# A change to a kernel

A Trainium2 kernel in raw Bass. Each change is traced through the code before it is run; then its result is given, and at the end why.

## The inputs

From the reference program:

~~~python
kernel_name = 'mk_seq_postln_d1_jaxref_r8_45ca34'
_drawn_inputs = setup_inputs
def setup_inputs(seed: int=0):
    np.random.seed(seed)
    _w = jnp.asarray
    def _L0_attn_setup():
        import jax, jax.numpy as jnp
        import numpy as np
        D_MODEL = 128
        NUM_HEADS = 16
        D_HEAD = D_MODEL // NUM_HEADS
        LAMBDA_INIT = 0.8
        EPS = 1e-05
        B, N = (4, 128)
        key = jax.random.key(seed)
        ks = jax.random.split(key, 10)
        w_scale = 1.0 / np.sqrt(D_MODEL)
        d2 = 2 * D_HEAD * NUM_HEADS
        return {'X': jax.random.normal(ks[0], (B, N, D_MODEL), jnp.float32), 'Wq': jax.random.normal(ks[1], (d2, D_MODEL), jnp.float32) * w_scale, 'Wk': jax.random.normal(ks[2], (d2, D_MODEL), jnp.float32) * w_scale, 'Wv': jax.random.normal(ks[3], (d2, D_MODEL), jnp.float32) * w_scale, 'Wo': jax.random.normal(ks[4], (D_MODEL, d2), jnp.float32) * w_scale, 'lq1': jax.random.normal(ks[5], (NUM_HEADS, D_HEAD), jnp.float32), 'lk1': jax.random.normal(ks[6], (NUM_HEADS, D_HEAD), jnp.float32), 'lq2': jax.random.normal(ks[7], (NUM_HEADS, D_HEAD), jnp.float32), 'lk2': jax.random.normal(ks[8], (NUM_HEADS, D_HEAD), jnp.float32), 'rms_scale': jnp.ones((2 * D_HEAD,), jnp.float32)}
    _L0_attn_in = _L0_attn_setup()
    def _L0_ffn_setup():
        import jax, jax.numpy as jnp
        import numpy as np
        key = jax.random.key(seed)
        k0, k1, k2, k3 = jax.random.split(key, 4)
        B, S, D, F, E = (8, 256, 128, 256, 8)
        x = jax.random.normal(k0, (B, S, D), dtype=jnp.float32)
        Wg = jax.random.normal(k1, (D, E), dtype=jnp.float32) * 0.02
        W1 = jax.random.normal(k2, (E, D, F), dtype=jnp.float32) * 0.02
        W2 = jax.random.normal(k3, (E, F, D), dtype=jnp.float32) * 0.02
        return {'x': x, 'Wg': Wg, 'W1': W1, 'W2': W2}
    _L0_ffn_in = _L0_ffn_setup()
    _d = {'L0_attn_X': _L0_attn_in['X'], 'L0_attn_Wq': _L0_attn_in['Wq'], 'L0_attn_Wk': _L0_attn_in['Wk'], 'L0_attn_Wv': _L0_attn_in['Wv'], 'L0_attn_Wo': _L0_attn_in['Wo'], 'L0_attn_lq1': _L0_attn_in['lq1'], 'L0_attn_lk1': _L0_attn_in['lk1'], 'L0_attn_lq2': _L0_attn_in['lq2'], 'L0_attn_lk2': _L0_attn_in['lk2'], 'L0_attn_rms_scale': _L0_attn_in['rms_scale'], 'L0_ffn_Wg': _L0_ffn_in['Wg'], 'L0_ffn_W1': _L0_ffn_in['W1'], 'L0_ffn_W2': _L0_ffn_in['W2']}
    _x0 = _d['L0_attn_X']
    _d['L0_attn_X'] = jax.random.normal(jax.random.fold_in(jax.random.key(seed), 1), (2, 1024, 128), dtype=_x0.dtype)
    del _x0
    return _d
def setup_inputs(seed=0):
    import zlib
    import numpy as np
    out = dict(_drawn_inputs(seed))
    spreads = {'L0_attn_rms_scale': (1.0, 0.2)}
    factors = {'L0_ffn_Wg': 8.0, 'L0_ffn_W1': 8.0, 'L0_ffn_W2': 8.0}
    for name, (base, spread) in spreads.items():
        noise = np.random.default_rng([zlib.crc32(name.encode()), seed]).standard_normal(out[name].shape)
        drawn = base * np.exp(spread * noise) if base else spread * noise
        out[name] = jnp.asarray(drawn.astype(out[name].dtype))
    for name, factor in factors.items():
        out[name] = (out[name] * factor).astype(out[name].dtype)
    return out
~~~

## The kernel

This version passes the check below. Parts that the changes do not touch are left out, as marked.

~~~python
from contextlib import ExitStack
import concourse.bass as bass
from concourse import mybir
ALU = mybir.AluOpType
ACT = mybir.ActivationFunctionType
AX = mybir.AxisListType
F32 = mybir.dt.float32
BF16 = mybir.dt.bfloat16
I32 = mybir.dt.int32
B, N, D = 2, 1024, 128
H, DH = 16, 8
E, F = 8, 256
T = B * N
CAP = T // E
LAMBDA_INIT, EPS = 0.8, 1e-5
SCALE = float(DH) ** -0.5
P = 128
BANK = 512
NT = N // P
TT = T // P
MAPS = 4
GB = 2 * H // MAPS
G = B * GB
ROWS = 9 * DH
SROWS = ROWS + 2
NBUF = 3
NRING = 4
NRING_B = 3
NSLOT = 6
COLS = 4
MAX_TILES = [7, 6, 4, 5, 0, 3, 1, 2]
FIRST_TILES = [3, 0, 1, 2, 7, 6, 4, 5]
SHIFT_LAG = 6
PIECE = 256
LEAD, LAG = 0.3, 0.26
FAR = 1 << 40
def spans(lo, hi):
    out = []
    while lo < hi:
        end = min(hi, (lo // BANK + 1) * BANK)
        out.append((lo, end))
        lo = end
    return out
LOAD_INC = 6 * 16
N_SMALL = P // (2 * DH) + 9
N_QK = B * 2 * 2 * 2
N_FIRST_QK = 4
N_EARLY_QK = 5
N_PROJ = N_QK + TT
PROJ_BANKS = 4
PROJ_FIRST = 9
PROJ_EVERY = 2
PROJ_ORDER = list(range(PROJ_FIRST)) + [i + d for i in range(PROJ_FIRST, N_QK) for d in (0, N_QK - PROJ_FIRST)] + list(range(2 * N_QK - PROJ_FIRST, N_PROJ))
STORED = [range(N_FIRST_QK), range(N_FIRST_QK, 6), range(6, 11), range(11, N_QK)]
SLOT_STORES = {1: 1, 2: 2, 4: 3}
WARM = 9
N_BITS = 30
SEARCH = N_BITS // 2
QUADS = TT // 4
HALF_Q = QUADS // B
N_HID = E * 2 * QUADS
Y_SOON = 3
Y_BLOCKS = [(4 * q, 4 * q + 4) for q in range(QUADS - 1)] + [(TT - 4, TT - 1), (TT - 1, TT)]
Y_UNITS = [(j, e) for j in range(len(Y_BLOCKS)) for e in range(E)]
Y_BANKS = [3, 4, 0, 5, 6, 7]
def max_units(tiles):
    out = []
    for i in tiles:
        for n, (a, z) in enumerate(spans(0, P * (i + 1))):
            maps = max(1, 1 << (BANK // (z - a)).bit_length() - 1)
            out += [(i, n, c, c + min(maps, MAPS), a, z) for c in range(0, MAPS, min(maps, MAPS))]
    return out
def holds_diagonal(unit):
    return unit[-1] > P * unit[0]
TILES = [(0, s) for s in range(NT // 2)] + [(1, s) for s in range(NT)]
NTILE = len(TILES)
def tile_span(j):
    half, s = TILES[j]
    return max(P * s, BANK * half), BANK * (half + 1)
def masked(j):
    return tile_span(j)[0] == P * TILES[j][1]
def tile_of(unit):
    return TILES.index((unit[3] // BANK, unit[0]))
def score_units(j):
    a, z = tile_span(j)
    maps = min(MAPS, max(1, 1 << (BANK // (z - a)).bit_length() - 1))
    return [(TILES[j][1], c, c + maps, a, z) for c in range(0, MAPS, maps)]
def pieces(j):
    a, z = tile_span(j)
    step_by = PIECE if TILES[j][1] else BANK
    return [(lo, min(lo + step_by, z)) for lo in range(a, z, step_by)]
def width(unit):
    return (unit[-1] - unit[-2]) * (unit[-3] - unit[-4])
MAX_ITEMS = [max_units(MAX_TILES if g else FIRST_TILES) for g in range(G)]
N_SCORE = [len(score_units(j)) for j in range(NTILE)]
# ... lines 96 to 132 left out
    def dense_step():
        nonlocal dve
        name, q = steps.pop(0)
        dve = max(dve, now + fill) + {"heads": 1300, "project": 2150, "x1": 650, "logits": 250}[name]
        dense_at[name, q] = dve + 100
        if (name, q) == ("project", HALF_Q - 1):
            dve += 2500
            for k in range(HALF_Q):
                dve += 1250
                dense_at["normal", k] = dve + 100
    def dense_ready():
        name, q = steps[0]
        if name == "heads":
            return dense_at.get(("heads", q - 1) if q else ("begin", 0), FAR)
        if name == "project":
            return max(dense_at["heads", q], dense_at["project", q - 1] if q else 0)
        return dense_at["normal" if name == "x1" else "x1", q]
# ... lines 150 to 164 left out
    def after_mask():
        nonlocal pool
        if stages and stages[0][0] <= pool:
            _, g, k = stages.pop(0)
            pool += (1060, 850, 735)[k]
            pool_order.append(("norm", g, k))
            if k < 2:
                stages.insert(0, (pool + 100, g, k + 1))
# ... lines 173 to 193 left out
    def flush_copies(start):
        nonlocal act
        while copies and copies[0][0] <= start:
            at, g, half = copies.pop(0)
            act = max(act, at) + 477
            act_order.append(("copy", g, half))
            copied[g, half] = act + 130
            if half:
                outs.extend([(act + 130 + wake, g, 0), (act + 130 + wake, g, 1)])
# ... lines 203 to 295 left out
PE_ORDER, DVE_ORDER, ACT_ORDER, POOL_ORDER = plan()
A_PLACE, A_LAST, B_THROUGH, B_OUT = {}, {}, {}, {}
# ... lines 298 to 320 left out
def build(nc, X, XT, WqT, WkT, WvT, WoT, lq1, lk1, lq2, lk2, rms, Wg, W1, W2, c_ident, c_causal, c_same, c_before,
          c_weight, c_step, out):
    parts_dram = nc.dram_tensor("parts", (2, 3, G * MAPS * DH, N), BF16).ap()
    first_dram = nc.dram_tensor("first", (3, 2, 2, MAPS * DH, BANK), BF16).ap()
    ctx = ExitStack()
    with ctx:
        def sb(name, shape, dt=F32):
            return ctx.enter_context(nc.sbuf_tensor(name, shape, dt))
        def sem(name):
            return ctx.enter_context(nc.semaphore(name))
        x_tok = sb("x_tok", [P, TT, D])
        xT = sb("xT", [P, T])
# ... lines 333 to 341 left out
        before = sb("before", [P, P])
# ... lines 343 to 354 left out
        def operand(whole, first, g, rows, c, a, z):
            if g:
                return whole[g % NBUF][0:rows, c, a:z]
            at = (a // BANK * MAPS + c) * BANK
            return first[0:rows, at + a % BANK:at + a % BANK + z - a]
        p_at = NBUF * nq
        probs = [arena[:, p_at + k * nq // 2:p_at + (k + 1) * nq // 2].rearrange("p (c n) -> p c n", c=MAPS) for k in range(NSLOT)]
        group_sb = a_b[:, 2 * nq:2 * nq + 3 * BANK].rearrange("p (r n) -> p r n", r=3)
# ... lines 363 to 366 left out
        rest = sb("rest", [P, 2, BANK])
# ... lines 368 to 415 left out
        width = GB * NT * 2 * 2 * DH
        sq_at, tok_at, oct_at = (2048, v_at), (NBUF * 2048 + 2048, v_at + width), (2 * 2048, late_at)
        o_tok = [arena[:, at:at + width].rearrange("p (t g h d) -> p t g h d", t=NT, g=GB, h=2) for at in tok_at]
        ocT = [arena[:, at:at + width].rearrange("p (q t a n) -> p q t a n", q=HALF_Q, t=4, a=2) for at in oct_at]
        y = o_all[:, 0:8, :, :, :].rearrange("p g t h d -> p (g t h d)").rearrange("p (t d) -> p t d", d=D)
        bank = [ctx.enter_context(nc.psum_tensor(f"bank{i}", [P, BANK], F32)) for i in range(8)]
        ring_a, ring_b, pv = bank[0:4], bank[4:7], bank[7]
        s_x = sem("s_x")
        s_wk = sem("s_wk")
        s_xrest = sem("s_xrest")
        s_warm = sem("s_warm")
        s_first = [sem(f"s_first{r}") for r in range(3)]
        s_half = [sem(f"s_half{h}") for h in range(2)]
        s_nlam = sem("s_nlam")
        s_x2 = sem("s_x2")
        s_masks = sem("s_masks")
        s_lam = sem("s_lam")
        s_w = sem("s_w")
        s_const = sem("s_const")
        s_pool_const = sem("s_pool_const")
        s_proj = sem("s_proj")
        s_gproj = sem("s_gproj")
        s_hi = sem("s_hi")
        s_rest = sem("s_rest")
        s_mid = sem("s_mid")
        s_lo = sem("s_lo")
        s_block = sem("s_block")
        s_brest = sem("s_brest")
# ... lines 444 to 482 left out
        s_selt = sem("s_selt")
        s_sel = sem("s_sel")
        s_gate = sem("s_gate")
        s_hid = sem("s_hid")
        s_gelu = sem("s_gelu")
        s_y = sem("s_y")
        s_yacc = sem("s_yacc")
        s_var = sem("s_var")
        s_std = sem("s_std")
        s_final = sem("s_final")
        s_out = sem("s_out")
        block = ctx.enter_context(nc.Block())
        def proj_bank(i):
            return bank[NRING + PROJ_ORDER.index(i) % PROJ_BANKS]
        def heads_bank(q):
            return 3 if q == 3 else 0
        def project_bank(q):
            return 0 if q == 3 else 2
        def x1_bank(q):
            return q % HALF_Q + q // HALF_Q
        def logits_bank(q):
            return 2 + q // HALF_Q
        def first_q_rows(h, r):
            rows, at, width, part = slice(3 * r * DH, 3 * (r + 1) * DH), h * MAPS * BANK, MAPS * BANK, 4 * MAPS * DH * BANK
            src = bass.AP(first_dram.tensor, r * part + h * DH * width, [[width, DH], [0, 3], [1, width]])
            return first_q[rows, at:at + width], src
        def first_k_rows(h, r):
            rows, at, width, part = slice(3 * r * DH, 3 * (r + 1) * DH), h * MAPS * BANK, MAPS * BANK, 4 * MAPS * DH * BANK
            src = bass.AP(first_dram.tensor, (2 + h) * DH * width, [[width, DH], [part, 3], [1, width]])
            return first_k[rows, at:at + width], src
        @block.sync
        def _(sp):
            sp.dma_start(xT[:, 0:BANK], XT[:, 0:BANK]).then_inc(s_x, 16)
            sp.dma_start(wq[:, :], WqT).then_inc(s_x, 16)
            sp.dma_start(xT[:, BANK:N], XT[:, BANK:N]).then_inc(s_xrest, 16)
            sp.wait_ge(s_x, 16 * 2)
            sp.dma_start(xT[:, N:T], XT[:, N:T]).then_inc(s_x2, 16)
            sp.dma_start(wv[:, :], WvT).then_inc(s_x2, 16)
            sp.dma_start(causal[:, BANK - P:BANK], c_causal).then_inc(s_masks, 16)
            sp.dma_start(ident[:, :], c_ident).then_inc(s_masks, 16)
            def store_first(r):
                sp.dma_start(first_dram[r].rearrange("q h f n -> (q h f) n"), group_sb[:, r, :]).then_inc(s_first[r], 16)
            def store(u):
                b, half, t0, qk = u // 8, u // 4 % 2, u // 2 % 2 * BANK, u % 2
                p0 = MAPS * DH if u < N_FIRST_QK else 0
                f0 = (2 * b + half) * P
                sp.dma_start(parts_dram[qk, :, f0 + p0:f0 + P, t0:t0 + BANK].rearrange("r p n -> p r n"),
                             part_sb[u][p0:P, :, :]).then_inc(s_stored[[u in x for x in STORED].index(True)], 16)
            def load(g):
                buf, row, group, part = g % NBUF, MAPS * N, MAPS * DH * N, G * MAPS * DH * N
                for r in range(3):
                    rows = slice(3 * r * DH, 3 * (r + 1) * DH)
                    q_src = bass.AP(parts_dram.tensor, g * group + r * part, [[row, DH], [0, 3], [1, row]])
                    k_src = bass.AP(parts_dram.tensor, g * group + 3 * part, [[row, DH], [part, 3], [1, row]])
                    sp.dma_start(q_op[buf][rows, :, :].rearrange("p c n -> p (c n)"), q_src).then_inc(s_load[buf], 16)
                    sp.dma_start(k_op[buf][rows, :, :].rearrange("p c n -> p (c n)"), k_src).then_inc(s_load[buf], 16)
            def shift(g):
                sp.wait_ge(s_afree, A_PLACE["shift", g] + 1)
                for r in range(2):
                    sp.dma_start(a_b[ROWS + r:ROWS + r + 1, g % NBUF * nq:(g % NBUF + 1) * nq].rearrange("a (x q) -> a x q", q=P),
                                 mT[r * MAPS * NT:(r + 1) * MAPS * NT, :]).then_inc(s_shift, 16)
            for r, done in enumerate((s_hi, s_mid, s_lo)):
                sp.wait_ge(done, 1)
                store_first(r)
            sp.wait_ge(s_pool_const, 1)
            for r in range(2):
                sp.wait_ge(s_first[r], 16)
                sp.dma_start(*first_q_rows(0, r)).then_inc(s_half[0], 16)
            sp.wait_ge(s_first[2], 16)
            for r in range(3):
                sp.dma_start(*first_k_rows(0, r)).then_inc(s_half[0], 16)
            sp.dma_start(*first_q_rows(0, 2)).then_inc(s_half[0], 16)
            for r in range(3):
                sp.dma_start(*first_q_rows(1, r)).then_inc(s_half[1], 16)
                sp.dma_start(*first_k_rows(1, r)).then_inc(s_half[1], 16)
            for m, v in enumerate((lq1, lk1, lq2, lk2)):
                sp.dma_start(lvec[:, m, :, :].rearrange("p h d -> p (h d)"),
                             v.rearrange("(a h) d -> a (h d)", a=1).partition_broadcast(P)).then_inc(s_lam, 16)
            for u in range(N_EARLY_QK):
                sp.wait_ge(s_lo, u + 2)
                store(u)
            sp.wait_ge(s_stored[0], 16 * len(STORED[0]))
            load(1)
            for u in range(N_EARLY_QK, N_QK):
                sp.wait_ge(s_blo, u - N_EARLY_QK + 1)
                store(u)
            shift(0)
            load(2)
            for k in range(1, len(STORED)):
                sp.wait_ge(s_stored[k], 16 * len(STORED[k]))
            small = [(rmscol[2 * DH * r:2 * DH * (r + 1), :], rms.rearrange("(n a) -> n a", a=1)) for r in range(P // (2 * DH))]
            small += [(same[:, :], c_same), (before[:, :], c_before),
# ... lines 575 to 583 left out
            for g in range(2, G):
# ... lines 585 to 587 left out
                shift(g)
            for j, (t0, t1) in enumerate(Y_BLOCKS):
                sp.wait_ge(s_final, j + 1)
                b, n0 = t0 // NT, t0 % NT * P
                sp.dma_start(out[b, n0:n0 + (t1 - t0) * P, :].rearrange("(t p) d -> p t d", p=P),
                             y[:, t0:t1, :]).then_inc(s_out, 16)
            sp.wait_ge(s_out, 16 * len(Y_BLOCKS))
        @block.gpsimd
        def _(pool):
            nc.gpsimd.memset(arena[64:P, NBUF * nq // 2:NBUF * nq].bitcast(I32), 0x3F803F80).then_inc(s_pool_const, 1)
            pool.wait_ge(s_pool_const, 1)
            nc.gpsimd.memset(v_grp[:, :, :, :, :], 0.0).then_inc(s_pool_const, 1)
            pool.wait_ge(s_pool_const, 2)
            nc.gpsimd.memset(v_grp[:, :, :, :, 2 * DH:2 * DH + 1], 1.0).then_inc(s_pool_const, 1)
            for e in range(E):
                nc.gpsimd.memset(order[:, e:e + 1], float(E - e)).then_inc(s_pool_const, 1)
            pool.wait_ge(s_pool_const, 3)
            def block_low(k):
                pool.wait_ge(s_bmid, k + 1)
                nc.gpsimd.tensor_tensor(out=part_sb[N_EARLY_QK + k][:, 2, :], in0=block_sb[:, k % 6, :],
                                        in1=part_sb[N_EARLY_QK + k][:, 1, :], op=ALU.subtract).then_inc(s_blo, 1)
            for k in range(N_QK - N_EARLY_QK):
                pool.wait_ge(s_block, k + 1)
                nc.gpsimd.tensor_tensor(out=block_sb[:, k % 6, :], in0=block_sb[:, k % 6, :],
                                        in1=part_sb[N_EARLY_QK + k][:, 0, :], op=ALU.subtract).then_inc(s_brest, 1)
                if k >= 1:
                    block_low(k - 1)
            block_low(N_QK - N_EARLY_QK - 1)
            pool.wait_ge(s_vcopy, TT)
            nc.gpsimd.tensor_copy(v_grp[:, 0, :, :, 0:2 * DH], v_all[:, 0, :, :, :]).then_inc(s_vgrp, 1)
            def waited(s, value):
                pool.wait_ge(s, value)
                pool.sem_inc(s_seen, 1)
            def over_sums(g):
                if g:
                    waited(s_ochain, 3 * g)
                waited(s_rinv, g + 1)
                nc.gpsimd.tensor_tensor(out=o_norm[:, :, :, :].rearrange("p t c d -> p (t c) d"),
                                        in0=o_tr[:, :, :, 0:2 * DH].rearrange("p t c d -> p (t c) d"),
                                        in1=rinv[:, :, :].rearrange("p t c -> p (t c)").unsqueeze(2).broadcast_to([P, NT * MAPS, 2 * DH]),
                                        op=ALU.mult).then_inc(s_ochain, 1)
            def weigh_second(g):
                waited(s_ochain, 3 * g + 1)
                if g == 0:
                    waited(s_nlam, 4)
                pool.sem_inc(s_ouse, 1)
                lam = nlam[:, g, :]
                for h in range(2):
                    last = nc.gpsimd.tensor_tensor(out=o_two[:, :, h, :], in0=o_norm[:, :, 2 * h + 1, :],
                                                   in1=lam[:, h:h + 1].unsqueeze(1).broadcast_to([P, NT, 2 * DH]), op=ALU.mult)
                last.then_inc(s_ochain, 1)
            def add_maps(g):
                waited(s_ochain, 3 * g + 2)
                nc.gpsimd.tensor_tensor(out=o_all[:, 1 + g, :, :, :], in0=o_norm[:, :, 0:MAPS:2, :],
                                        in1=o_two[:, :, :, :], op=ALU.add).then_inc(s_ochain, 1)
            for kind, g, what in POOL_ORDER:
                if kind == "mask":
                    slot = (g * NTILE + what) % NSLOT
                    waited(s_bfree, B_THROUGH[g, what])
                    nc.gpsimd.affine_select(out=probs[slot][:, :, 0:P], in_=probs[slot][:, :, 0:P], compare_op=ALU.is_ge,
                                            fill=0.0, base=0, pattern=[[0, MAPS], [1, P]],
                                            channel_multiplier=-1).then_inc(s_mask, 1)
                elif kind == "values":
                    nc.gpsimd.tensor_copy(v_grp[:, g % NBUF, :, :, 0:2 * DH].rearrange("p h t d -> p (h t) d"),
                                          v_all[:, g, :, :, :].rearrange("p h t d -> p (h t) d")).then_inc(s_vgrp, 1)
                else:
                    (over_sums, weigh_second, add_maps)[what](g)
        @block.scalar
        def _(act):
            nc.scalar.dma_start(wk[:, :], WkT).then_inc(s_wk, 16)
            def early(k):
                return (group_sb, bank[1]) if k == 0 else (part_sb[k - 1], proj_bank(k - 1))
            def mid(k):
                act.wait_ge(s_rest, k + 1)
                nc.scalar.activation(early(k)[0][:, 1, :], rest[:, k % 2, :], ACT.Copy).then_inc(s_mid, 1)
            for k in range(1 + N_EARLY_QK):
                if k:
                    act.wait_ge(s_proj, k)
                else:
                    act.wait_ge(s_gproj, 1)
                nc.scalar.activation(early(k)[0][:, 0, :], early(k)[1][:, :], ACT.Copy).then_inc(s_hi, 1)
                if k >= 1:
                    mid(k - 1)
            mid(N_EARLY_QK)
            def block_mid(k):
                act.wait_ge(s_brest, k + 1)
                nc.scalar.activation(part_sb[N_EARLY_QK + k][:, 1, :], block_sb[:, k % 6, :], ACT.Copy).then_inc(s_bmid, 1)
            def copy_values(t):
                act.wait_ge(s_vproj, t + 1)
                b, i = t // NT, t % NT
                nc.scalar.activation(v_all[:, b * GB:(b + 1) * GB, :, i, :],
                                     proj_bank(N_QK + t)[:, 0:2 * DH * H].rearrange("p (g h d) -> p g h d", g=GB, h=2),
                                     ACT.Copy).then_inc(s_vcopy, 1)
            for u in range(N_EARLY_QK, N_QK):
                k = u - N_EARLY_QK
                act.wait_ge(s_proj, u + 1)
                if k >= 6:
                    act.wait_ge(s_blo, k - 5)
                nc.scalar.activation(block_sb[:, k % 6, :], proj_bank(u)[:, :], ACT.Copy)
                nc.scalar.activation(part_sb[u][:, 0, :], proj_bank(u)[:, :], ACT.Copy).then_inc(s_block, 1)
                if u >= PROJ_FIRST:
                    copy_values(u - PROJ_FIRST)
                if k >= 1:
                    block_mid(k - 1)
            block_mid(N_QK - N_EARLY_QK - 1)
            for t in range(N_QK - PROJ_FIRST, TT):
                copy_values(t)
            act.wait_ge(s_stored[0], 16 * len(STORED[0]))
            def copy_out(g, half):
                act.wait_ge(s_pfree, NSLOT + g * NTILE + (NTILE if half else NT // 2))
                nc.scalar.activation(oT[:, half * BANK:(half + 1) * BANK], pv[:, :], ACT.Copy).then_inc(s_ocopy, 1)
            def out_transposed(g, half, idx):
                if half == 0 and g:
                    act.wait_ge(s_ouse, g)
                act.wait_ge(s_bfill, idx + 1)
                nc.scalar.activation(o_tr[:, 4 * half:4 * half + 4, :, :].rearrange("p t c d -> p (t c d)"), ring_b[idx % NRING_B][:, :],
                                     ACT.Copy).then_inc(s_bfree, 1)
            def score(g, unit, idx):
                s, c0, c1, a, z = unit
# ... lines 707 to 729 left out
            def exponentials(b):
                act.wait_ge(s_lgsub, b + 1)
                nc.scalar.activation(key[:, b * NT:(b + 1) * NT, :], pr[:, b * NT:(b + 1) * NT, :], ACT.Exp).then_inc(s_lgexp, 1)
            exponentials(0)
            for kind, i in late_order():
# ... lines 735 to 743 left out
                elif kind == "heads":
                    act.wait_ge(s_oct, i + 1)
                    nc.scalar.activation(ocT[1][:, i % HALF_Q, 0:2, :, :].rearrange("p t a n -> p (t a n)"), bank[heads_bank(i)][:, :], ACT.Copy)
                    nc.scalar.activation(ocT[1][:, i % HALF_Q, 2:4, :, :].rearrange("p t a n -> p (t a n)"), bank[heads_bank(i) + 1][:, :],
                                         ACT.Copy).then_inc(s_octc, 1)
                elif kind == "x1":
                    act.wait_ge(s_x1t, i + 1)
                    nc.scalar.activation(xT[:, i * BANK:(i + 1) * BANK], bank[x1_bank(i)][:, :], ACT.Copy).then_inc(s_x1tc, 1)
                elif kind == "exp":
                    exponentials(i)
            for j, (t0, t1) in enumerate(Y_BLOCKS):
                act.wait_ge(s_var, j + 1)
                nc.scalar.activation(rstd[:, t0:t1], rstd[:, t0:t1], ACT.Sqrt).then_inc(s_std, 1)
        @block.vector
        def _(dve):
            nc.vector.memset(ones[:, :], 1.0).then_inc(s_warm, 1)
            nc.vector.memset(causal[:, 0:BANK - P], 0.0).then_inc(s_const, 1)
            nc.vector.memset(m_parts[:, :, :], 0.0)
            nc.vector.memset(m_raw[:, :, :, :, :], -3.0e38).then_inc(s_const, 1)
            def early(k):
                return (group_sb, bank[1]) if k == 0 else (part_sb[k - 1], proj_bank(k - 1))
            def low(k):
                dve.wait_ge(s_mid, k + 1)
                nc.vector.tensor_tensor(out=early(k)[0][:, 2, :], in0=rest[:, k % 2, :], in1=early(k)[0][:, 1, :],
                                        op=ALU.subtract).then_inc(s_lo, 1)
            for k in range(1 + N_EARLY_QK):
                dve.wait_ge(s_hi, k + 1)
                if k >= 2:
                    dve.wait_ge(s_lo, k - 1)
                nc.vector.tensor_tensor(out=rest[:, k % 2, :], in0=early(k)[1][:, :], in1=early(k)[0][:, 0, :],
                                        op=ALU.subtract).then_inc(s_rest, 1)
                if k >= 1:
                    low(k - 1)
            low(N_EARLY_QK)
            dve.wait_ge(s_masks, 16 * 2)
            nc.vector.tensor_copy(identb[:, :], ident[:, :]).then_inc(s_const, 1)
            def weigh_vectors():
                dve.wait_ge(s_lam, 16 * 4)
                nc.vector.tensor_tensor(out=lprod[:, :, :, :], in0=lvec[:, 0:4:2, :, :], in1=lvec[:, 1:4:2, :, :], op=ALU.mult).then_inc(s_nlam, 1)
                dve.wait_ge(s_nlam, 1)
                nc.vector.tensor_reduce(out=lsum[:, :, :], in_=lprod[:, :, :, :], axis=AX.X, op=ALU.add).then_inc(s_nlam, 1)
            def weigh_maps():
                dve.wait_ge(s_lexp, 1)
                for b in range(B):
                    nc.vector.scalar_tensor_tensor(out=nlam[:, b * GB:(b + 1) * GB, :].rearrange("p g h -> p (g h)"),
                                                   in0=lexp[:, 1, :], scalar=-LAMBDA_INIT, in1=lexp[:, 0, :],
                                                   op0=ALU.add, op1=ALU.subtract).then_inc(s_nlam, 1)
            dve.wait_ge(s_const, 3)
            def take_max(g, unit, slot):
# ... lines 793 to 795 left out
                if holds_diagonal(unit):
                    for c in range(c0, c1):
                        here = slice((c - c0) * w, (c - c0 + 1) * w)
                        last = nc.vector.tensor_tensor_reduce(out=summed[:, slot, here], in0=src[:, here],
                                                              in1=causal[:, BANK - w:BANK], scale=1.0, scalar=-3.0e38,
                                                              op0=ALU.add, op1=ALU.max, accum_out=to[:, c:c + 1])
                    return last
                return nc.vector.tensor_reduce(out=to[:, c0:c1], in_=src[:, 0:(c1 - c0) * w].rearrange("p (c k) -> p c k", k=w),
                                               axis=AX.X, op=ALU.max)
            def split_max(g, k):
                if k == 0:
                    dve.wait_ge(s_afree, A_LAST[g] + 1)
                    dve.wait_ge(s_mchain, 3 * g)
                    nc.vector.tensor_reduce(out=m_neg[:, :], in_=m_raw[:, g % 2, :, :, :].rearrange("p c t n -> p (c t) n"),
                                            axis=AX.X, op=ALU.max, negate=True).then_inc(s_mchain, 1)
                elif k == 1:
                    dve.wait_ge(s_mchain, 3 * g + 1)
                    nc.vector.tensor_copy(m_parts[:, 0, :], m_neg[:, :]).then_inc(s_mchain, 1)
                else:
                    dve.wait_ge(s_mchain, 3 * g + 2)
                    nc.vector.tensor_tensor(out=m_parts[:, 1, :], in0=m_neg[:, :], in1=m_parts[:, 0, :],
                                            op=ALU.subtract).then_inc(s_mchain, 1)
            def copy_shift(g, idx):
                if g:
                    dve.wait_ge(s_shift, 32 * g)
                nc.vector.tensor_copy(mT[:, :], ring_a[idx % NRING][0:2 * MAPS * NT, 0:P]).then_inc(s_afree, 1)
            def invert_sums(g):
                dve.wait_ge(s_bfree, B_OUT[g])
                nc.vector.reciprocal(rinv[:, :, :], o_tr[:, :, :, 2 * DH]).then_inc(s_rinv, 1)
            idx = 0
            for kind, g, what in DVE_ORDER:
# ... lines 827 to 844 left out
            def link(ins):
                chain[0] += 1
                ins.then_inc(s_dchain, 1)
                dve.wait_ge(s_dchain, chain[0])
            V = nc.vector
            def invert_root(x, n):
                g, s = guess[:, 0:n], step[:, 0:n]
                link(V.tensor_scalar(g.bitcast(I32), x.bitcast(I32), 1, None, ALU.logical_shift_right))
                link(V.tensor_scalar(g.bitcast(I32), g.bitcast(I32), -1.0, float(0x5F3759DF), ALU.mult, ALU.add))
                for k in range(3):
                    link(V.scalar_tensor_tensor(out=s, in0=g, scalar=-0.5, in1=g, op0=ALU.mult, op1=ALU.mult))
                    link(V.tensor_tensor(out=s, in0=s, in1=x, op=ALU.mult))
                    link(V.scalar_tensor_tensor(out=x if k == 2 else g, in0=s, scalar=1.5, in1=g, op0=ALU.add, op1=ALU.mult))
            def squares(g0, g1):
                b = g0 // GB
                n = (g1 - g0) * NT * 2
                at = sq_at[b] + (g0 - b * GB) * NT * 2 * 2 * DH
                sq = arena[:, at:at + n * 2 * DH].rearrange("p (n d) -> p n d", d=2 * DH)
                flat = o_all[:, 1 + g0:1 + g1, :, :, :].rearrange("p g t h d -> p (g t h) d")
                link(V.tensor_tensor(out=sq, in0=flat, in1=flat, op=ALU.mult))
                link(V.tensor_reduce(out=ss[:, g0 * NT * 2:g1 * NT * 2], in_=sq, axis=AX.X, op=ALU.add))
            def normalise_heads(b):
                n = GB * NT * 2
                ssb = ss[:, b * n:(b + 1) * n]
                link(V.tensor_scalar(ssb, ssb, 1.0 / (2 * DH), EPS, ALU.mult, ALU.add))
                invert_root(ssb, n)
                inv = ssb.rearrange("p (g t h) -> p g t h", g=GB, t=NT)
                for h in range(2):
                    last = V.tensor_tensor(out=o_tok[b][:, :, :, h, :].rearrange("p t g d -> p g t d"),
                                           in0=o_all[:, 1 + b * GB:1 + (b + 1) * GB, :, h, :],
                                           in1=inv[:, :, :, h].unsqueeze(3).broadcast_to([P, GB, NT, 2 * DH]), op=ALU.mult)
                last.then_inc(s_onorm, 1)
            def quad_stats(x, t0, t1):
                for t in range(t0, t1):
                    last = V.bn_stats(stats[:, t, :], x[:, t, :])
                link(last)
                for t in range(t0, t1):
                    last = V.bn_aggr(mv[:, t, :], stats[:, t, :])
                link(last)
                return V.tensor_scalar(rstd[:, t0:t1], mv[:, t0:t1, 1], EPS, None, ALU.add)
            def quad_normalised(x, t0, t1):
                for t in range(t0, t1):
                    last = V.tensor_scalar(x[:, t, :], x[:, t, :], mv[:, t, 0:1], rstd[:, t:t + 1], ALU.subtract, ALU.mult)
                return last
            def residual(q):
                dve.wait_ge(s_proj_o, q + 1)
                xq = x_tok[:, 4 * q:4 * q + 4, :].rearrange("p t d -> p (t d)")
                V.tensor_tensor(out=xq, in0=bank[project_bank(q)][:, :], in1=xq, op=ALU.add).then_inc(s_x1sum, 1)
                dve.wait_ge(s_x1sum, q + 1)
                link(quad_stats(x_tok, 4 * q, 4 * q + 4))
            def first_layernorm(b):
                invert_root(rstd[:, b * NT:(b + 1) * NT], NT)
                for q in range(b * HALF_Q, (b + 1) * HALF_Q):
                    quad_normalised(x_tok, 4 * q, 4 * q + 4).then_inc(s_x1, 1)
            def router_logits(b):
                tiles = slice(b * NT, (b + 1) * NT)
                dve.wait_ge(s_logit, (b + 1) * HALF_Q)
                at = b * NT * E
                link(V.tensor_copy(lg[:, tiles, :], bank[logits_bank(b * HALF_Q)][:, at:at + NT * E].rearrange("p (t e) -> p t e", e=E)))
                link(V.tensor_reduce(out=rt1[:, tiles], in_=lg[:, tiles, :], axis=AX.X, op=ALU.max))
                V.tensor_tensor(out=pr[:, tiles, :], in0=lg[:, tiles, :], in1=rt1[:, tiles].unsqueeze(2).broadcast_to([P, NT, E]),
                                op=ALU.subtract).then_inc(s_lgsub, 1)
            dve.wait_ge(s_w, 16 * N_SMALL)
            link(V.tensor_scalar(wo[:, :, :], wo[:, :, :], rmscol[:, 0:1], 1.0 - LAMBDA_INIT, ALU.mult, ALU.mult))
# ... lines 909 to 921 left out
            for q in range(HALF_Q):
                dve.wait_ge(s_x1t, q + 1)
                V.tensor_copy(xT[:, q * BANK:(q + 1) * BANK], bank[x1_bank(q)][:, :]).then_inc(s_x1tc, 1)
            router_logits(0)
            V.tensor_copy(sameb[:, :], same[:, :])
# ... lines 927 to 938 left out
            def wide(x):
                return x.unsqueeze(2).broadcast_to([P, TT, E])
# ... lines 941 to 986 left out
            dve.wait_ge(s_gate, 1)
            for j, (t0, t1) in enumerate(Y_BLOCKS):
                for e in range(E):
                    i = Y_UNITS.index((j, e))
# ... lines 991 to 997 left out
                    last.then_inc(s_yacc, 1)
                dve.wait_ge(s_yacc, (j + 1) * E)
                quad_stats(y, t0, t1).then_inc(s_var, 1)
                dve.wait_ge(s_std, j + 1)
                link(V.reciprocal(rstd[:, t0:t1], rstd[:, t0:t1]))
                quad_normalised(y, t0, t1).then_inc(s_final, 1)
        @block.tensor
        def _(pe):
            def projection(i):
                place = PROJ_ORDER.index(i)
                dst, last = proj_bank(i), PROJ_ORDER[place - PROJ_BANKS] if place >= PROJ_BANKS else -1
                if 0 <= last < N_EARLY_QK:
                    pe.wait_ge(s_rest, last + 2)
                elif N_EARLY_QK <= last < N_QK:
                    pe.wait_ge(s_block, last - N_EARLY_QK + 1)
                elif last >= N_QK:
                    pe.wait_ge(s_vcopy, last - N_QK + 1)
                if i < N_QK:
                    b, half, w, t0 = i // 8, i // 4 % 2, (wq, wk)[i % 2], i // 2 % 2 * BANK
                    nc.tensor.matmul(dst[:, :], w[:, half * P:(half + 1) * P],
                                     xT[:, b * N + t0:b * N + t0 + BANK], start=True, stop=True).then_inc(s_proj, 1)
                else:
                    t = i - N_QK
                    nc.tensor.matmul(dst[:, 0:2 * DH * H], xT[:, t * P:(t + 1) * P], wv[:, :],
                                     start=True, stop=True).then_inc(s_vproj, 1)
            pe.wait_ge(s_warm, 1)
            for i in range(WARM):
                nc.tensor.matmul(bank[0][:, 0:P], ones[:, :], ones[:, :], start=True, stop=True)
            def keep_busy(cols, dst=bank[0]):
                nc.tensor.matmul(dst[:, 0:cols], wq[:, 0:P], xT[:, 0:cols], start=True, stop=True)
            def keep_shape():
                for j in range(COLS):
                    nc.tensor.matmul(pv[32 * j:32 * (j + 1), :], identb[:, 32 * j:32 * (j + 1)],
                                     identb[:, :].unsqueeze(1).broadcast_to([P, BANK // P, P]), start=True, stop=True)
            pe.wait_ge(s_x, 16 * 2)
            for j, w in enumerate((wq, wk)):
                if w is wk:
                    pe.wait_ge(s_wk, 16)
                for h in range(2):
                    if (w, h) == (wq, 1):
                        pe.wait_ge(s_xrest, 16)
                    last = nc.tensor.matmul(bank[1][64 * j + 32 * h:64 * j + 32 * (h + 1), :], w[:, 0:MAPS * DH],
                                            xT[:, h * BANK:(h + 1) * BANK], start=True, stop=True)
            last.then_inc(s_gproj, 1)
            for i in range(PROJ_BANKS):
                projection(i)
            for i in range(PROJ_BANKS, PROJ_FIRST - 1):
                keep_busy(PIECE)
                projection(i)
            pe.wait_ge(s_x2, 16 * 2)
            keep_busy(PIECE)
            projection(PROJ_FIRST - 1)
            keep_busy(BANK)
            def max_unit(g, unit, idx):
                i, n, c0, c1, a, z = unit
                if idx >= NRING:
                    pe.wait_ge(s_afree, idx - NRING + 1)
                for c in range(c0, c1):
                    at = (c - c0) * (z - a)
                    for j in range(COLS):
                        last = nc.tensor.matmul(ring_a[idx % NRING][32 * j:32 * (j + 1), at:at + z - a],
                                                operand(q_op, first_q, g, ROWS, c, i * P + 32 * j, i * P + 32 * (j + 1)),
                                                operand(k_op, first_k, g, ROWS, c, a, z), start=True, stop=True)
                last.then_inc(s_afill, 1)
            def shift_unit(g, idx):
                pe.wait_ge(s_mchain, 3 * (g + 1))
                pe.wait_ge(s_afree, idx - NRING + 1)
                for r in range(2):
                    last = nc.tensor.matmul(ring_a[idx % NRING][MAPS * NT * r:MAPS * NT * (r + 1), 0:P], m_parts[:, r, :], identb[:, :],
                                            start=True, stop=True)
                last.then_inc(s_afill, 1)
            def score_unit(g, unit, idx):
                s, c0, c1, a, z = unit
                if idx >= NRING_B:
                    pe.wait_ge(s_bfree, idx - NRING_B + 1)
                for c in range(c0, c1):
                    at = (c - c0) * (z - a)
                    for j in range(COLS):
                        last = nc.tensor.matmul(ring_b[idx % NRING_B][32 * j:32 * (j + 1), at:at + z - a],
                                                operand(k_op, first_k, g, SROWS, c, s * P + 32 * j, s * P + 32 * (j + 1)),
                                                operand(q_op, first_q, g, SROWS, c, a, z), start=True, stop=True)
                last.then_inc(s_bfill, 1)
            def out_unit(g, half, idx):
                pe.wait_ge(s_ocopy, 2 * g + half + 1)
                pe.wait_ge(s_bfree, idx - NRING_B + 1)
                for t in range(4):
                    last = nc.tensor.transpose(ring_b[idx % NRING_B][:, t * P:(t + 1) * P],
                                               oT[:, half * BANK + t * P:half * BANK + (t + 1) * P], ident[:, :])
                last.then_inc(s_bfill, 1)
            def products(g, j, span):
# ... lines 1088 to 1097 left out
                for c in range(MAPS):
                    last = nc.tensor.matmul(pv[32 * c:32 * c + 32, a - half * BANK:z - half * BANK],
                                            v_grp[:, g % NBUF, c // 2, s, :],
                                            probs[tile % NSLOT][:, c, a - base:z - base],
# ... lines 1102 to 1104 left out
            def heads(q):
                pe.wait_ge(s_onorm, q // HALF_Q + 1)
                if 1 <= q < HALF_Q:
                    pe.wait_ge(s_octc, q)
                for t in range(4):
                    for a in range(2):
                        last = nc.tensor.transpose(bank[heads_bank(q) + t // 2][:, (t % 2 * 2 + a) * P:(t % 2 * 2 + a + 1) * P],
                                                   o_tok[q // HALF_Q][:, 4 * (q % HALF_Q) + t, 4 * a:4 * a + 4, :, :].rearrange("p g h d -> p (g h d)"),
                                                   ident[:, :])
                last.then_inc(s_oct, 1)
            def project(q):
                pe.wait_ge(s_octc, q + 1)
                if q:
                    pe.wait_ge(s_x1sum, q)
                for t in range(4):
                    for a in range(2):
                        last = nc.tensor.matmul(bank[project_bank(q)][:, t * D:(t + 1) * D], ocT[q // HALF_Q][:, q % HALF_Q, t, a, :],
                                                wo[:, a, :], start=a == 0, stop=a == 1)
                last.then_inc(s_proj_o, 1)
            def x1_transposed(q):
                pe.wait_ge(s_x1, q + 1)
                for t in range(4):
                    last = nc.tensor.transpose(bank[x1_bank(q)][:, t * P:(t + 1) * P], x_tok[:, 4 * q + t, :], ident[:, :])
                last.then_inc(s_x1t, 1)
            def logits(q):
                pe.wait_ge(s_x1tc, q + 1)
                for t in range(4 * q, 4 * q + 4):
                    last = nc.tensor.matmul(bank[logits_bank(q)][:, t * E:(t + 1) * E], xT[:, t * P:(t + 1) * P], wg[:, :],
                                            start=True, stop=True)
                last.then_inc(s_logit, 1)
            pe.wait_ge(s_const, 3)
            pe.wait_ge(s_half[0], LOAD_INC)
            pe.sem_inc(s_pfree, NSLOT)
            to_logits = {"heads": heads, "project": project, "x1": x1_transposed, "logits": logits}
            a_idx = b_idx = 0
            to_project = PROJ_ORDER[PROJ_FIRST:]
            for kind, g, what in PE_ORDER:
                if kind == "max":
                    if g and what == MAX_ITEMS[g][0]:
                        pe.wait_ge(s_load[g % NBUF], (g // NBUF + (g % NBUF > 0)) * LOAD_INC)
                    elif not g and what[0] == NT - 1 and what[2] == what[4] == 0:
                        pe.wait_ge(s_half[1], LOAD_INC)
                    max_unit(g, what, a_idx)
                    a_idx += 1
# ... lines 1149 to 1171 left out
            def hidden(i):
                b, e, f, q = i // (2 * HALF_Q * E), i // (2 * HALF_Q) % E, i // HALF_Q % 2, i % HALF_Q
                if i >= 3:
                    pe.wait_ge(s_gelu, i - 2)
                n0 = (b * HALF_Q + q) * BANK
                nc.tensor.matmul(bank[5 + i % 3][:, :], w1[:, e, f * P:(f + 1) * P], xT[:, n0:n0 + BANK],
                                 start=True, stop=True).then_inc(s_hid, 1)
            def expert_out(i):
                j, e = Y_UNITS[i]
# ... lines 1181 to 1194 left out
            for kind, i in late_order():
# ... lines 1196 to 1199 left out
                elif kind == "probs":
                    pe.wait_ge(s_prob, 1)
                    nc.tensor.transpose(bank[0][:, 0:P], pr[:, :, :].rearrange("p t e -> p (t e)"), ident[:, :]).then_inc(s_prt, 1)
                elif kind == "search":
                    pe.wait_ge(s_count, i + 1)
                    nc.tensor.matmul(bank[1][:, 0:3], sameb[:, :], cnt[:, 0:3], start=True, stop=True).then_inc(s_total, 1)
                elif kind == "ties":
                    pe.wait_ge(s_tie, 1)
                    nc.tensor.matmul(bank[1][:, 8:9], sameb[:, :], cnt[:, 0:1], start=True, stop=True)
                    nc.tensor.matmul(bank[1][:, 16:17], beforeb[:, :], cnt[:, 1:2], start=True, stop=True).then_inc(s_tiesum, 1)
                elif kind == "y":
                    expert_out(i)
                elif kind == "picked":
                    pe.wait_ge(s_selt, 1)
                    nc.tensor.transpose(bank[2][:, 0:P], selT[:, :], ident[:, :]).then_inc(s_sel, 1)
            for i in range(Y_SOON, len(Y_UNITS)):
                expert_out(i)
_INS = ["X", "XT", "WqT", "WkT", "WvT", "WoT", "lq1", "lk1", "lq2", "lk2", "rms", "Wg", "W1", "W2",
        "c_ident", "c_causal", "c_same", "c_before", "c_weight", "c_step"]
def kernel(**inputs):
# ... lines 1220 to 1245 left out
    args = [nc.dram_tensor(n, a.shape, mybir.dt.from_np(a.dtype), kind="ExternalInput").ap() for n, a in ins.items()]
    args.append(nc.dram_tensor("out", (B, N, D), F32, kind="ExternalOutput").ap())
# ... lines 1248 to 1250 left out
~~~

## The check

Each version is built for the chip and then run in the instruction-level simulator with its race detector on. The run must end, and the outputs must be finite and agree with the reference within bounds. A version can fail by a data race, a semaphore race, a deadlock, NaN or inf, wrong values, a read of memory that it has not written, or a refusal by the build. The simulator fills memory that was never written with NaN and refuses most reads of bytes that still belong to an earlier tile.

## Change 1, to the kernel above

~~~diff
--- before.py
+++ after.py
@@ -54,6 +54,7 @@
 STORED = [range(N_FIRST_QK), range(N_FIRST_QK, 6), range(6, 11), range(11, N_QK)]
 SLOT_STORES = {1: 1, 2: 2, 4: 3}
 WARM = 9
+HALVES = (slice(0, PIECE), slice(PIECE, BANK))
 N_BITS = 30
 SEARCH = N_BITS // 2
 QUADS = TT // 4
@@ -425,6 +426,7 @@
         s_xrest = sem("s_xrest")
         s_warm = sem("s_warm")
         s_first = [sem(f"s_first{r}") for r in range(3)]
+        s_half_k = sem("s_half_k")
         s_half = [sem(f"s_half{h}") for h in range(2)]
         s_nlam = sem("s_nlam")
         s_x2 = sem("s_x2")
@@ -492,6 +494,8 @@
         s_final = sem("s_final")
         s_out = sem("s_out")
         block = ctx.enter_context(nc.Block())
+        def group_half(c):
+            return bank[3 if c.start else 1][:, 0:PIECE]
         def proj_bank(i):
             return bank[NRING + PROJ_ORDER.index(i) % PROJ_BANKS]
         def heads_bank(q):
@@ -542,15 +546,13 @@
                     sp.dma_start(a_b[ROWS + r:ROWS + r + 1, g % NBUF * nq:(g % NBUF + 1) * nq].rearrange("a (x q) -> a x q", q=P),
                                  mT[r * MAPS * NT:(r + 1) * MAPS * NT, :]).then_inc(s_shift, 16)
             for r, done in enumerate((s_hi, s_mid, s_lo)):
-                sp.wait_ge(done, 1)
+                sp.wait_ge(done, 2)
                 store_first(r)
             sp.wait_ge(s_pool_const, 1)
             for r in range(2):
                 sp.wait_ge(s_first[r], 16)
                 sp.dma_start(*first_q_rows(0, r)).then_inc(s_half[0], 16)
             sp.wait_ge(s_first[2], 16)
-            for r in range(3):
-                sp.dma_start(*first_k_rows(0, r)).then_inc(s_half[0], 16)
             sp.dma_start(*first_q_rows(0, 2)).then_inc(s_half[0], 16)
             for r in range(3):
                 sp.dma_start(*first_q_rows(1, r)).then_inc(s_half[1], 16)
@@ -559,7 +561,7 @@
                 sp.dma_start(lvec[:, m, :, :].rearrange("p h d -> p (h d)"),
                              v.rearrange("(a h) d -> a (h d)", a=1).partition_broadcast(P)).then_inc(s_lam, 16)
             for u in range(N_EARLY_QK):
-                sp.wait_ge(s_lo, u + 2)
+                sp.wait_ge(s_lo, u + 3)
                 store(u)
             sp.wait_ge(s_stored[0], 16 * len(STORED[0]))
             load(1)
@@ -602,6 +604,10 @@
             for e in range(E):
                 nc.gpsimd.memset(order[:, e:e + 1], float(E - e)).then_inc(s_pool_const, 1)
             pool.wait_ge(s_pool_const, 3)
+            for r in range(3):
+                pool.wait_ge(s_first[r], 16)
+            for r in range(3):
+                nc.gpsimd.dma_start(*first_k_rows(0, r)).then_inc(s_half_k, 16)
             def block_low(k):
                 pool.wait_ge(s_bmid, k + 1)
                 nc.gpsimd.tensor_tensor(out=part_sb[N_EARLY_QK + k][:, 2, :], in0=block_sb[:, k % 6, :],
@@ -658,15 +664,18 @@
             def early(k):
                 return (group_sb, bank[1]) if k == 0 else (part_sb[k - 1], proj_bank(k - 1))
             def mid(k):
+                act.wait_ge(s_rest, k + 2)
+                nc.scalar.activation(early(k)[0][:, 1, :], rest[:, k % 2, :], ACT.Copy).then_inc(s_mid, 1)
+            act.wait_ge(s_gproj, 1)
+            for c in HALVES:
+                nc.scalar.activation(group_sb[:, 0, c], group_half(c), ACT.Copy).then_inc(s_hi, 1)
+            for k, c in enumerate(HALVES):
                 act.wait_ge(s_rest, k + 1)
-                nc.scalar.activation(early(k)[0][:, 1, :], rest[:, k % 2, :], ACT.Copy).then_inc(s_mid, 1)
-            for k in range(1 + N_EARLY_QK):
-                if k:
-                    act.wait_ge(s_proj, k)
-                else:
-                    act.wait_ge(s_gproj, 1)
+                nc.scalar.activation(group_sb[:, 1, c], rest[:, 0, c], ACT.Copy).then_inc(s_mid, 1)
+            for k in range(1, 1 + N_EARLY_QK):
+                act.wait_ge(s_proj, k)
                 nc.scalar.activation(early(k)[0][:, 0, :], early(k)[1][:, :], ACT.Copy).then_inc(s_hi, 1)
-                if k >= 1:
+                if k >= 2:
                     mid(k - 1)
             mid(N_EARLY_QK)
             def block_mid(k):
@@ -763,16 +772,22 @@
             def early(k):
                 return (group_sb, bank[1]) if k == 0 else (part_sb[k - 1], proj_bank(k - 1))
             def low(k):
-                dve.wait_ge(s_mid, k + 1)
+                dve.wait_ge(s_mid, k + 2)
                 nc.vector.tensor_tensor(out=early(k)[0][:, 2, :], in0=rest[:, k % 2, :], in1=early(k)[0][:, 1, :],
                                         op=ALU.subtract).then_inc(s_lo, 1)
-            for k in range(1 + N_EARLY_QK):
+            for k, c in enumerate(HALVES):
                 dve.wait_ge(s_hi, k + 1)
+                nc.vector.tensor_tensor(out=rest[:, 0, c], in0=group_half(c), in1=group_sb[:, 0, c], op=ALU.subtract).then_inc(s_rest, 1)
+            for k, c in enumerate(HALVES):
+                dve.wait_ge(s_mid, k + 1)
+                nc.vector.tensor_tensor(out=group_sb[:, 2, c], in0=rest[:, 0, c], in1=group_sb[:, 1, c], op=ALU.subtract).then_inc(s_lo, 1)
+            for k in range(1, 1 + N_EARLY_QK):
+                dve.wait_ge(s_hi, k + 2)
                 if k >= 2:
-                    dve.wait_ge(s_lo, k - 1)
+                    dve.wait_ge(s_lo, k)
                 nc.vector.tensor_tensor(out=rest[:, k % 2, :], in0=early(k)[1][:, :], in1=early(k)[0][:, 0, :],
                                         op=ALU.subtract).then_inc(s_rest, 1)
-                if k >= 1:
+                if k >= 2:
                     low(k - 1)
             low(N_EARLY_QK)
             dve.wait_ge(s_masks, 16 * 2)
@@ -1007,7 +1022,7 @@
                 place = PROJ_ORDER.index(i)
                 dst, last = proj_bank(i), PROJ_ORDER[place - PROJ_BANKS] if place >= PROJ_BANKS else -1
                 if 0 <= last < N_EARLY_QK:
-                    pe.wait_ge(s_rest, last + 2)
+                    pe.wait_ge(s_rest, last + 3)
                 elif N_EARLY_QK <= last < N_QK:
                     pe.wait_ge(s_block, last - N_EARLY_QK + 1)
                 elif last >= N_QK:
@@ -1036,8 +1051,9 @@
                 for h in range(2):
                     if (w, h) == (wq, 1):
                         pe.wait_ge(s_xrest, 16)
-                    last = nc.tensor.matmul(bank[1][64 * j + 32 * h:64 * j + 32 * (h + 1), :], w[:, 0:MAPS * DH],
-                                            xT[:, h * BANK:(h + 1) * BANK], start=True, stop=True)
+                    for c in HALVES:
+                        last = nc.tensor.matmul(group_half(c)[64 * j + 32 * h:64 * j + 32 * (h + 1), :], w[:, 0:MAPS * DH],
+                                                xT[:, h * BANK + c.start:h * BANK + c.stop], start=True, stop=True)
             last.then_inc(s_gproj, 1)
             for i in range(PROJ_BANKS):
                 projection(i)
@@ -1133,7 +1149,8 @@
                                             start=True, stop=True)
                 last.then_inc(s_logit, 1)
             pe.wait_ge(s_const, 3)
-            pe.wait_ge(s_half[0], LOAD_INC)
+            pe.wait_ge(s_half[0], LOAD_INC // 2)
+            pe.wait_ge(s_half_k, LOAD_INC // 2)
             pe.sem_inc(s_pfree, NSLOT)
             to_logits = {"heads": heads, "project": project, "x1": x1_transposed, "logits": logits}
             a_idx = b_idx = 0
~~~

### Trace

1. The hunks in order.
 - `HALVES` = columns 0:256 and 256:512.
 - New semaphore `s_half_k`.
 - `group_half(c)` gives `bank[1]` or `bank[3]`, columns 0:256.
 - SP waits for 2, not 1, on `s_hi`, `s_mid`, `s_lo` before each `store_first`. It drops the three `first_k_rows(0, r)` loads, and `store(u)` waits `s_lo` u+3.
 - Pool waits for all `s_first` and issues those loads on `s_half_k`.
 - ACT and DVE handle the group block in two halves, with later counts raised by one.
 - PE: `projection` waits `s_rest` last+3; the group matmuls are split over banks 1 and 3; the start gate becomes `s_half[0]` 48 plus `s_half_k` 48.

2. Names and shapes. `HALVES` is module-level and `group_half` is defined in `build` before the engine bodies. A slice variable `c` indexes `group_sb[:, 0, c]` and `rest[:, 0, c]`, both 128x256, matching `group_half(c)`. The loop variable `c` is local to each engine body; printed nested functions such as `max_unit` bind their own.

3. Group matmuls. For j in 0,1 and h in 0,1 the partitions are 64j+32h up to +32: 0, 32, 64, 96. `w[:, 0:32]` gives 32 rows. The moving operand is `xT[:, h*512+0 : h*512+256]`, then `h*512+256 : h*512+512`, 256 columns each. Eight matmuls fill all four quadrants of banks 1 and 3, columns 0:256, each a single start/stop matmul. Is any read cell unwritten? The readers take exactly `[:, 0:PIECE]`, so none is. Inputs: `s_x` 32 covers xT 0:512 and wq; `s_xrest` precedes the h=1 reads; `s_wk` precedes wk. `last` is the eighth matmul and carries `s_gproj`. The PSUM page of the Trainium skill says matmuls complete in program order, so `s_gproj` 1 covers all eight.

4. Can two engines meet in one bank? ACT reads bank 1 (hi=1), then bank 3 (hi=2). DVE reads bank 1 after `s_hi` 1, while ACT may be in bank 3: separate banks. DVE reads bank 3 after hi=2, when ACT has finished it. PE meanwhile writes banks 4 to 7 by `projection` and bank 0 by `keep_busy`. The bank × quadrant rule in the Trainium skill's PSUM page is kept.

5. Bank 3 is also `ring_a[3]`, and `max_unit` with idx 3 has no `s_afree` wait. Could PE overwrite it before DVE's read? PE first passes `s_rest` 3 in `projection(4)`; DVE completes its half subtractions (1, 2) before the third increment. DVE's read itself followed `s_hi` 2, so ACT's read is covered too. Ordered twice over, since `s_half[0]` 48 also follows `s_lo` 2.

6. Counts by hand. Halves give hi 1,2; rest 1,2; mid 1,2; lo 1,2. For k=1..5 each gives k+2.
 - k=1: ACT waits `s_proj` 1, hi becomes 3; DVE waits hi 3, writes `rest[:, 1, :]`, rest=3.
 - k=2: ACT copies (hi=4), then `mid(1)` waits rest 3, giving mid=3. DVE waits hi 4 and `s_lo` 2, writes `rest[:, 0, :]`, rest=4, then `low(1)` waits mid 3, giving lo=3.
 - k=3: DVE waits lo 3, which is `low(1)`, the last reader of `rest[:, 1, :]`.
 - k=5: DVE waits hi 7 and lo 5 (`low(3)`), rest=7; `low(4)` waits mid 6; `low(5)` waits mid 7.
 Every value exists and names its producer.

7. Does removing the k=1 call lose `mid(0)` or `low(0)`? The half loops replace both. At k=2 `rest[:, 0, :]` is overwritten: ACT's reads are covered by DVE having waited mid 1 and 2, and DVE's own by lo 2.

8. A same-engine read-after-write on DVE needs a wait or an explicit drain: the DVE page of the Trainium skill says that the DRAIN after every DVE op does not make it safe. The half lows read `rest` written by DVE: DVE waits `s_mid` k+1, and ACT passed `s_rest` k+1 before that, so the write has completed. ACT's mid output in `group_sb[:, 1, c]` is read after the same wait. Closed.

9. `projection`: at place 4, last=0, wait `s_rest` 3, which is k=1 reading `proj_bank(0)`. At place 8, last=4, wait 7, which is k=5. Is there a cycle? `projection(8)` needs rest 7, which needs `s_proj` 5 from `projection(4)`, which needs only rest 3. No cycle.

10. SP. `store_first(0)` after hi 2, (1) after mid 2, (2) after lo 2: each plane is complete. `store(0)` waits lo 3 (`low(1)`, part 0); `store(4)` waits lo 7 (`low(5)`). The maximum is 7, so all are reachable.

11. The moved loads. Source `first_dram` planes are written by SP's three stores. Pool waits `s_first[0..2]` at 16 each, full counts, before issuing, so the DRAM reads are ordered. Destination rows 48:72 overlap the Pool memset on partitions 64:128 if `first_k` lies there; Pool passed `s_pool_const` 1 and later 3 before the DMAs, which closes that overwrite. The dtype is BF16 at the source with no cast evident, and each row is a contiguous 2048-element run (4096 B), so descriptors are few. A plain copy is legal from GpSimd.

12. Can Pool's new block hang? `s_first` depends on SP, which depends on ACT, DVE and PE only up to lo 2; none of those waits for `s_blo` or `s_brest` before that. SP's own `s_pool_const` 1 wait is served by Pool's first memset, before the new wait. ACT's `s_blo` wait comes only after its early loop.

13. Gate arithmetic: LOAD_INC=96. `s_half[0]` now gets three q loads, 48; `s_half_k` gets three k loads, 48. Both waits require every load, so no partial count can pass. `s_half[1]` keeps six loads, and SP has waited all `s_first` before them. `group_sb` overlays `a_b` buffer 2; `load(2)` follows SP's own `s_first` waits, which remain.

14. The later writes of `shift(0)` to the first-operand area, on partitions 72 and 73, do not touch rows 48:72. Later loads follow PE progress where printed. The allocation of SWDGE scratch in `kernel` and any unseen wait on `s_half[0]` are in left-out lines; nothing printed contradicts them.

15. Weighing: counts, banks and DMA order all close. The riskiest new access is the half in `bank[3]`, read by ACT and DVE and later reused as `ring_a[3]`; `pe.wait_ge(s_rest, last + 3)` closes it. The GpSimd-issued k loads come next, closed by `pool.wait_ge(s_first[r], 16)` and `pe.wait_ge(s_half_k, LOAD_INC // 2)`. The forecast is a pass.

Verdict before the run: it passes the check (chance of passing: 86 in 100).

### Result

The version passed the check.

## Why change 1 passed

A near version failed with a data race:

~~~text
PsumBankConflict: PSUM bank conflict (core 0): DVE READ(bank1) and the earlier Activation READ(bank1) both use PSUM bank 1, partitions 0-31, and nothing orders them: the earlier instruction is Activation instruction #3 and engine DVE is only synchronized with Activation instructions through #2.
Prior Instruction I-978 : ACT Activation out=[dt.bfloat16@arena_set+8448:[[65536, 128], [1, 256]]] in=[dt.float32@bank1_set+256:[[512, 128], [1, 256]], 0, 1, 0] func=ActivationFunctionType.Copy  update:S[s_hi]++1
[cut]
~~~

From that version to this one (the hunks that bear on the fault; 3 others are left out):

~~~diff
--- before.py
+++ after.py
@@ -494,4 +495,6 @@
         s_out = sem("s_out")
         block = ctx.enter_context(nc.Block())
+        def group_half(c):
+            return bank[3 if c.start else 1][:, 0:PIECE]
         def proj_bank(i):
             return bank[NRING + PROJ_ORDER.index(i) % PROJ_BANKS]
@@ -666,5 +669,5 @@
             act.wait_ge(s_gproj, 1)
             for c in HALVES:
-                nc.scalar.activation(group_sb[:, 0, c], bank[1][:, c], ACT.Copy).then_inc(s_hi, 1)
+                nc.scalar.activation(group_sb[:, 0, c], group_half(c), ACT.Copy).then_inc(s_hi, 1)
             for k, c in enumerate(HALVES):
                 act.wait_ge(s_rest, k + 1)
@@ -775,5 +778,5 @@
             for k, c in enumerate(HALVES):
                 dve.wait_ge(s_hi, k + 1)
-                nc.vector.tensor_tensor(out=rest[:, 0, c], in0=bank[1][:, c], in1=group_sb[:, 0, c], op=ALU.subtract).then_inc(s_rest, 1)
+                nc.vector.tensor_tensor(out=rest[:, 0, c], in0=group_half(c), in1=group_sb[:, 0, c], op=ALU.subtract).then_inc(s_rest, 1)
             for k, c in enumerate(HALVES):
                 dve.wait_ge(s_mid, k + 1)
@@ -1049,6 +1052,7 @@
                     if (w, h) == (wq, 1):
                         pe.wait_ge(s_xrest, 16)
-                    last = nc.tensor.matmul(bank[1][64 * j + 32 * h:64 * j + 32 * (h + 1), :], w[:, 0:MAPS * DH],
-                                            xT[:, h * BANK:(h + 1) * BANK], start=True, stop=True)
+                    for c in HALVES:
+                        last = nc.tensor.matmul(group_half(c)[64 * j + 32 * h:64 * j + 32 * (h + 1), :], w[:, 0:MAPS * DH],
+                                                xT[:, h * BANK + c.start:h * BANK + c.stop], start=True, stop=True)
             last.then_inc(s_gproj, 1)
             for i in range(PROJ_BANKS):
~~~

The riskiest place is DVE's first half subtraction. It waits only for `s_hi` 1, so ACT may still be copying the second half. `group_half` puts that half in `bank[3]` and the first in `bank[1]`, so the two engines read different banks. When DVE turns to `bank[3]`, `dve.wait_ge(s_hi, k + 1)` with k=1 orders it after ACT's second copy.

In the near version both halves were `bank[1][:, c]`. The message names ACT instruction #3, reading `bank1_set+256`, against a DVE read of bank 1. DVE was synchronized only through #2, which the code shows is likely the first half copy. Disjoint columns do not help. The PSUM page states that two engines' reads of one bank and 32-partition quadrant collide, and the message reports that pair.

PE writes banks 1 and 3 before `s_gproj`, on the last of eight matmuls. The reuse of bank 3 by `ring_a[3]` comes after PE has passed `s_rest` 3.

This version gives the Pool loads their own `s_half_k`, and PE waits for 48 on it and 48 on `s_half[0]`. The hunks left out probably hold this, so the near version likely raised `s_half[0]` from both SP and Pool. What the shared semaphore would do was not reported.

The trace in hindsight. The forecast was right; step 4 decided it. Step 11 is true but names only the third load's rows in "Destination rows 48:72": the three `first_k_rows(0, r)` loads write rows 0:24, 24:48 and 48:72, so 0:72 in all. If `first_k` lies under the memset of partitions 64:128, the overlap is 64:72. Step 14 is as narrow in "do not touch rows 48:72"; `shift` writes rows 72 and 73, outside 0:72, so its conclusion about `shift` holds for all three loads. The other counts recompute. Steps 11 and 14 leaned on left-out lines: the place of `first_k`, and `kernel`. The pass settles the raised counts and the Pool loads for the simulator. It settles nothing about the chip.

To carry over. When a PSUM block is split so that a second engine starts on one half while the first still works on the other, check that the halves lie in different banks or quadrants, even if both engines only read.
